# A change to a kernel

A Trainium2 kernel in raw Bass. Each change is traced through the code before it is run; then its result is given, and at the end why.

## The inputs

From the reference program:

~~~python
kernel_name = 'mk_adj_seq_d1_adj_r2_a7f8b7'
~~~

The reference program's inputs, by name, type and shape:

~~~text
x: float32 [8, 1024, 256]
adj: float32 [8, 1024, 1024]
L0_gnn_Wq: float32 [256, 256]
L0_gnn_bq: float32 [256]
L0_gnn_Wk: float32 [256, 256]
L0_gnn_bk: float32 [256]
L0_gnn_Wv: float32 [256, 256]
L0_gnn_bv: float32 [256]
L0_gnn_Wo: float32 [256, 256]
L0_gnn_bo: float32 [256]
L0_gnn_gamma: float32 [256]
L0_gnn_beta: float32 [256]
~~~

## The kernel

This version passes the check below.

~~~python
from contextlib import ExitStack
import concourse.bass as bass
from concourse import mybir
F32 = mybir.dt.float32
F32R = mybir.dt.float32r
ALU = mybir.AluOpType
ACT = mybir.ActivationFunctionType
P = 128
B, N, D, H = 8, 1024, 256, 8
DK = D // H
DC = D // P
SCALE = float(DK) ** -0.5
LN_EPS = 1e-05
ADJ_MIN = 1e-08
NEVER = 3.0e38
HALVES = 2
TOK = N // HALVES
TT = TOK // P
OUTS = 6
QT = 2
PAIR = QT * P
PAIRS = B * N // PAIR
PPB = N // PAIR
UNITS = H * QT
QUADS = 2
QH = H // QUADS
KT = N // P
HK = KT // 2
AHEAD = 2
LSLOTS = 4
GROUPS = P // DK
K_PART = [0, 1, 0, 1]
Q_PART = [0, 0, 1, 1]
PV_STEPS = {2: (0,), 3: (1,), 4: (2,), 5: (3,), 6: (4,), 7: (5,), 8: (6, 7)}
INV_STEP = 1
OUT_STEP = 10
RING = 3
USES = []
for _j in range(UNITS):
    USES.append(("a", _j))
    if _j % 8 == INV_STEP:
        USES.append(("inv", 1 - _j // 8))
    if _j - OUT_STEP in range(QT):
        USES.append(("out", _j - OUT_STEP))
    USES.append(("b", _j))
assert len(USES) % RING == 0 and (USES.index(("out", 1)) - USES.index(("out", 0))) == RING
SCALAR_TAKES_A = (6, 14)
def unit(j):
    return 2 * (j // 4) + j % 2, (j % 4) // 2
def evacuator(use):
    return "vector" if use[0] == "a" and use[1] not in SCALAR_TAKES_A else "scalar"
def evacuated(use, engine):
    return sum(x[0] in "ab" and evacuator(x) == engine for x in USES[:USES.index(use) + 1])
VECTOR_EVACS = evacuated(USES[-1], "vector")
SCALAR_EVACS = evacuated(USES[-1], "scalar")
def bank_of(use):
    return USES.index(use) % RING
def graph_attention(nc, x, xT, adj, wqT, wkT, wvT, woT, bq, bk, bv, bo, gamma, beta, out):
    x_rows = x.rearrange("b t d -> (b t) d")
    adj_rows = adj.rearrange("b q k -> (b q) k")
    out_rows = out.rearrange("b t d -> (b t) d")
    q_dram = nc.dram_tensor("q_parts", (2 * D, B * N), F32, kind="Internal").ap()
    k_dram = nc.dram_tensor("k_parts", (2 * D, B * N), F32, kind="Internal").ap()
    v_dram = nc.dram_tensor("v_scratch", (B * N, D), F32, kind="Internal").ap()
    q_store = q_dram.rearrange("(l m p) t -> p m l t", l=2, m=DC)
    k_store = k_dram.rearrange("(l m p) t -> p m l t", l=2, m=DC)
    with ExitStack() as ctx:
        def sb(name, shape, dt=F32, scope=ctx):
            return scope.enter_context(nc.sbuf_tensor(name, shape, dt))
        def sem(name):
            return ctx.enter_context(nc.semaphore(name))
        ident = sb("ident", [P, P])
        bq_col = sb("bq_col", [P, DC])
        bqs_col = sb("bqs_col", [P, DC])
        bk_col = sb("bk_col", [P, DC])
        bv_row = sb("bv_row", [P, D])
        bo_row = sb("bo_row", [P, D])
        gamma_row = sb("gamma_row", [P, D])
        beta_row = sb("beta_row", [P, D])
        wo = sb("wo", [P, DC, D])
        minus_half = sb("minus_half", [P, QT])
        k_stack = sb("k_stack", [P, H, N], F32R)
        q_stack = [sb(f"q_stack{q}", [P, QH, PAIR], F32R) for q in range(QUADS)]
        v_sb = sb("v_sb", [P, KT, D])
        adj_in = [sb(f"adj_in{t}", [P, N]) for t in range(QT)]
        log_adj = [sb(f"log_adj{t}", [P, N]) for t in range(QT)]
        neg_logits = [sb(f"neg_logits{s}", [P, N]) for s in range(LSLOTS)]
        neg_max = [sb(f"neg_max{s}", [P, 1]) for s in range(LSLOTS)]
        probs = [sb(f"probs{s}", [P, N]) for s in range(2)]
        row_sum = [sb(f"row_sum{q}", [P, QT, QH]) for q in range(QUADS)]
        inv_sum = [sb(f"inv_sum{q}", [P, QT, QH]) for q in range(QUADS)]
        inv_wide = [sb(f"inv_wide{q}", [P, QT, QH, DK]) for q in range(QUADS)]
        inv_bcast = [sb(f"inv_bcast{q}", [P, PAIR]) for q in range(QUADS)]
        attn_T = [sb(f"attn_T{q}", [P, PAIR]) for q in range(QUADS)]
        x_bo = sb("x_bo", [P, QT, D])
        resid = sb("resid", [P, QT, D])
        stats = sb("stats", [P, QT, 6])
        mean_var = sb("mean_var", [P, QT, 2])
        rstd = sb("rstd", [P, 2, QT])
        normed = sb("normed", [P, QT, D])
        with ExitStack() as early:
            w_raw = [sb(f"w_raw{i}", [P, DC, D], F32, early) for i in range(3)]
            w_hi = [sb(f"w_hi{i}", [P, DC, D], F32R, early) for i in range(3)]
            w_lo = [sb(f"w_lo{i}", [P, DC, D], F32R, early) for i in range(3)]
            xT_in = [sb(f"xT_in{h}", [P, DC, TOK], F32, early) for h in range(HALVES)]
            x_hi = [sb(f"x_hi{h}", [P, DC, TOK], F32R, early) for h in range(HALVES)]
            x_lo = [sb(f"x_lo{h}", [P, DC, TOK], F32R, early) for h in range(HALVES)]
            k_out = [sb(f"k_out{h}", [P, DC, 2, TOK], F32R, early) for h in range(HALVES)]
            q_out = [sb(f"q_out{h}", [P, DC, 2, TOK], F32R, early) for h in range(HALVES)]
            v_out = [sb(f"v_out{h}", [P, TT, D], F32, early) for h in range(HALVES)]
        probs_T = [sb(f"probs_T{q}", [P, QH, KT, PAIR]) for q in range(QUADS)]
        with nc.psum_tensor("proj", [P, OUTS, TOK], F32) as proj:
            pass
        score = [ctx.enter_context(nc.psum_tensor(f"score{s}", [P, N], F32)) for s in range(2)]
        ring = [ctx.enter_context(nc.psum_tensor(f"ring{s}", [P, TOK], F32)) for s in range(RING)]
        attn = ctx.enter_context(nc.psum_tensor("attn", [P, TOK], F32))
        weights_in = sem("weights_in")
        consts_in = sem("consts_in")
        ident_ready = sem("ident_ready")
        bias_scaled = sem("bias_scaled")
        w_hi_ready = sem("w_hi_ready")
        w_lo_ready = sem("w_lo_ready")
        xT_loaded = [sem(f"xT_loaded{h}") for h in range(HALVES)]
        x_hi_ready = sem("x_hi_ready")
        x_lo_ready = sem("x_lo_ready")
        proj_ready = sem("proj_ready")
        proj_hi_done = sem("proj_hi_done")
        proj_done = sem("proj_done")
        stored = [sem(f"stored{h}") for h in range(HALVES)]
        k_loaded = [sem(f"k_loaded{i}") for i in range(H // 2)]
        q_loaded = [sem(f"q_loaded{q}") for q in range(QUADS)]
        v_loaded = sem("v_loaded")
        adj_loaded = [sem(f"adj_loaded{t}") for t in range(QT)]
        x_loaded = sem("x_loaded")
        adj_clipped = sem("adj_clipped")
        log_adj_ready = sem("log_adj_ready")
        scores_ready = sem("scores_ready")
        logits_ready = sem("logits_ready")
        probs_ready = sem("probs_ready")
        half_a_ready = sem("half_a_ready")
        half_b_ready = sem("half_b_ready")
        vector_evac = sem("vector_evac")
        scalar_evac = sem("scalar_evac")
        inv_ready = sem("inv_ready")
        inv_widened = sem("inv_widened")
        pv_done = sem("pv_done")
        inv_broadcast = sem("inv_broadcast")
        inv_copied = sem("inv_copied")
        attn_ready = sem("attn_ready")
        out_proj_ready = sem("out_proj_ready")
        x_bo_ready = sem("x_bo_ready")
        resid_ready = sem("resid_ready")
        bn_step = sem("bn_step")
        stats_ready = sem("stats_ready")
        ln_step = sem("ln_step")
        normed_ready = sem("normed_ready")
        out_stored = sem("out_stored")
        def over_steps(eng, body):
            body(0, True, False)
            with eng.Fori(1, B - 1) as b:
                body(b, False, False)
            body(B - 1, False, True)
        def over_pairs(eng, body):
            body(0, False, True, True)
            with eng.Fori(1, PAIRS - 1) as g:
                body(g, True, True, True)
            body(PAIRS - 1, True, True, False)
            body(PAIRS, True, False, False)
        def at(eng, value):
            return value if isinstance(value, int) else eng.to_reg(value)
        block = ctx.enter_context(nc.Block())
        @block.sync
        def _(sp):
            for i, w in enumerate((wkT, wqT, wvT)):
                sp.dma_start(w_raw[i][:], w.rearrange("(c p) n -> p c n", p=P)).then_inc(weights_in, 16)
            def load_xT(b, h):
                sp.dma_start(xT_in[h][:], xT.rearrange("b (c p) t -> p b c t", p=P)
                             [:, bass.ds(b, 1), :, h * TOK:(h + 1) * TOK].rearrange("p o c t -> p (o c) t")).then_inc(xT_loaded[h], 16)
            for h in range(HALVES):
                load_xT(0, h)
            sp.dma_start(bq_col[:], bq).then_inc(consts_in, 16)
            sp.dma_start(bk_col[:], bk).then_inc(consts_in, 16)
            for row, vec in ((bv_row, bv), (bo_row, bo), (gamma_row, gamma), (beta_row, beta)):
                sp.dma_start(row[:], vec.partition_broadcast(P)).then_inc(consts_in, 16)
            sp.dma_start(wo[:], woT.rearrange("(c p) n -> p c n", p=P)).then_inc(consts_in, 16)
            def load_k(i, b):
                for gr in range(GROUPS):
                    row = K_PART[gr] * D + 2 * i * DK
                    sp.dma_start(k_stack[gr * DK:(gr + 1) * DK, 2 * i:2 * i + 2, :].bitcast(F32),
                                 k_dram[row:row + 2 * DK, bass.ds(b * N, N)]
                                 .rearrange("(h d) t -> d h t", h=2)).then_inc(k_loaded[i], 16)
            def load_q(q, g):
                for gr in range(GROUPS):
                    row = Q_PART[gr] * D + q * P
                    sp.dma_start(q_stack[q][gr * DK:(gr + 1) * DK, :, :].bitcast(F32),
                                 q_dram[row:row + P, bass.ds(g * PAIR, PAIR)]
                                 .rearrange("(h d) t -> d h t", h=QH)).then_inc(q_loaded[q], 16)
            def load_v(b):
                sp.dma_start(v_sb[:], v_dram[bass.ds(b * N, N), :]
                             .rearrange("(k p) d -> p k d", p=P)).then_inc(v_loaded, 16)
            def load_adj(t, g):
                sp.dma_start(adj_in[t][:], adj_rows[bass.ds(g * PAIR + t * P, P), :]).then_inc(adj_loaded[t], 16)
            def project(b, first, last):
                for h in range(HALVES):
                    n = HALVES * b + h
                    if not last:
                        sp.wait_ge(weights_in, 16 * 3)
                        sp.wait_ge(x_hi_ready, n + 1)
                        sp.wait_ge(x_lo_ready, n + 1)
                        load_xT(b + 1, h)
                    elif h == 0:
                        for t in range(QT):
                            load_adj(t, 0)
                    else:
                        for half in range(HALVES):
                            sp.wait_ge(stored[half], 16 * 5)
                        load_k(0, 0)
                        load_q(0, 0)
                    for dst, src, done in ((k_store, k_out[h], 2), (q_store, q_out[h], 4)):
                        count = at(sp, OUTS * n + done)
                        sp.wait_ge(weights_in, 16 * 3)
                        sp.wait_ge(proj_done, count)
                        for m in range(DC):
                            sp.dma_start(dst[:, m, :, bass.ds(n * TOK, TOK)],
                                         src[:, m].bitcast(F32)).then_inc(stored[h], 16)
                    count = at(sp, OUTS * n + OUTS)
                    sp.wait_ge(weights_in, 16 * 3)
                    sp.wait_ge(proj_done, count)
                    sp.dma_start(v_dram[bass.ds(n * TOK, TOK), :].rearrange("(k p) d -> p k d", p=P),
                                 v_out[h][:]).then_inc(stored[h], 16)
            over_steps(sp, project)
            for i in range(1, H // 2):
                load_k(i, 0)
            load_q(1, 0)
            load_v(0)
            for h in range(HALVES):
                sp.wait_ge(stored[h], 16 * 5 * B)
            for t in range(QT):
                count = at(sp, t + 1)
                sp.wait_ge(weights_in, 16 * 3)
                sp.wait_ge(log_adj_ready, count)
                load_adj(t, 1)
            def attend(g, batch, new_batch, last_of_batch, more, more_adj):
                if last_of_batch and more:
                    count = at(sp, UNITS * g + 4)
                    sp.wait_ge(weights_in, 16 * 3)
                    sp.wait_ge(scores_ready, count)
                    load_k(0, batch + 1)
                if more:
                    count = at(sp, UNITS * g + 8)
                    sp.wait_ge(weights_in, 16 * 3)
                    sp.wait_ge(scores_ready, count)
                    load_q(0, g + 1)
                    if last_of_batch:
                        load_k(1, batch + 1)
                if new_batch:
                    count = at(sp, QUADS * g)
                    sp.wait_ge(weights_in, 16 * 3)
                    sp.wait_ge(pv_done, count)
                    load_v(batch)
                if last_of_batch and more:
                    count = at(sp, UNITS * g + 12)
                    sp.wait_ge(weights_in, 16 * 3)
                    sp.wait_ge(scores_ready, count)
                    load_k(2, batch + 1)
                if not (isinstance(g, int) and g == 0):
                    count = at(sp, QT * g)
                    sp.wait_ge(weights_in, 16 * 3)
                    sp.wait_ge(resid_ready, count)
                sp.dma_start(x_bo[:], x_rows[bass.ds(g * PAIR, PAIR), :]
                             .rearrange("(s p) d -> p s d", p=P)).then_inc(x_loaded, 16)
                if more:
                    count = at(sp, UNITS * g + 16)
                    sp.wait_ge(weights_in, 16 * 3)
                    sp.wait_ge(scores_ready, count)
                    load_q(1, g + 1)
                    if last_of_batch:
                        load_k(3, batch + 1)
                if more_adj:
                    for t in range(QT):
                        count = at(sp, QT * g + QT + t + 1)
                        sp.wait_ge(weights_in, 16 * 3)
                        sp.wait_ge(log_adj_ready, count)
                        load_adj(t, g + 2)
                if not (isinstance(g, int) and g == 0):
                    store_out(g - 1)
            def store_out(g):
                count = at(sp, g + 1)
                sp.wait_ge(weights_in, 16 * 3)
                sp.wait_ge(normed_ready, count)
                sp.dma_start(out_rows[bass.ds(g * PAIR, PAIR), :].rearrange("(s p) d -> p s d", p=P),
                             normed[:]).then_inc(out_stored, 16)
            def batch_of_pairs(b, first, last):
                g = PPB * b
                attend(g, b, not first, False, True, True)
                attend(g + 1, b, False, False, True, True)
                attend(g + 2, b, False, False, True, not last)
                attend(g + 3, b, False, True, not last, not last)
            over_steps(sp, batch_of_pairs)
            store_out(PAIRS - 1)
            sp.wait_ge(out_stored, 16 * PAIRS)
        @block.tensor
        def _(pe):
            pe.wait_ge(w_hi_ready, 3)
            pe.wait_ge(w_lo_ready, 3)
            def project(b, first, last):
                for h in range(HALVES):
                    n = HALVES * b + h
                    pe.wait_ge(x_hi_ready, n + 1)
                    pe.wait_ge(x_lo_ready, n + 1)
                    for i, w in ((0, 0), (1, 0), (2, 1), (3, 1)):
                        if not (first and h == 0):
                            pe.wait_ge(proj_done, OUTS * (n - 1) + i + 1)
                        m = i % DC
                        terms = [(wp, xp, c) for c in range(DC)
                                 for wp, xp in ((w_hi, x_hi), (w_hi, x_lo), (w_lo, x_hi))]
                        for s, (wp, xp, c) in enumerate(terms):
                            mm = nc.tensor.matmul(proj[:, i, :], wp[w][:, c, m * P:(m + 1) * P], xp[h][:, c, :],
                                                  start=(s == 0), stop=(s == len(terms) - 1))
                        mm.then_inc(proj_ready, 1)
                    for i in (4, 5):
                        if not (first and h == 0):
                            pe.wait_ge(proj_done, OUTS * (n - 1) + i + 1)
                        for half in range(2):
                            t = 2 * (i - 4) + half
                            terms = [(xp, wp, c) for c in range(DC)
                                     for xp, wp in ((x_hi, w_hi), (x_lo, w_hi), (x_hi, w_lo))]
                            for s, (xp, wp, c) in enumerate(terms):
                                mm = nc.tensor.matmul(proj[:, i, half * D:(half + 1) * D],
                                                      xp[h][:, c, t * P:(t + 1) * P], wp[2][:, c, :],
                                                      start=(s == 0), stop=(s == len(terms) - 1))
                        mm.then_inc(proj_ready, 1)
            over_steps(pe, project)
            pe.wait_ge(proj_done, OUTS * HALVES * B)
            pe.wait_ge(ident_ready, 1)
            pe.wait_ge(consts_in, 16 * 7)
            def scores(g, j, first):
                head, t = unit(j)
                quad = j // 8
                if j % 8 == 0:
                    pe.wait_ge(q_loaded[quad], 16 * GROUPS * (g + 1))
                if j % 4 == 0:
                    pe.wait_ge(k_loaded[j // 4], 16 * GROUPS * ((g >> 2) + 1))
                if not (first and j < 2):
                    pe.wait_ge(logits_ready, UNITS * g + j - 1)
                for n in range(2):
                    mm = nc.tensor.matmul(score[j % 2][:, n * TOK:(n + 1) * TOK],
                                          q_stack[quad][:, head % QH, t * P:(t + 1) * P],
                                          k_stack[:, head, n * TOK:(n + 1) * TOK], start=True, stop=True)
                mm.then_inc(scores_ready, 1)
            def ring_free(g, use, first):
                i = USES.index(use)
                before = USES[(i - RING) % len(USES)]
                pairs_back = 1 if i < RING else 0
                if first and (pairs_back or before[0] == "out" or before == ("inv", 1)):
                    return
                if before[0] == "out":
                    pe.wait_ge(resid_ready, QT * (g - 1) + before[1] + 1)
                elif before[0] == "inv":
                    pe.wait_ge(inv_copied, QUADS * g + 1 - before[1])
                elif evacuator(before) == "vector":
                    pe.wait_ge(vector_evac, VECTOR_EVACS * (g - pairs_back) + evacuated(before, "vector"))
                else:
                    pe.wait_ge(scalar_evac, SCALAR_EVACS * (g - pairs_back) + evacuated(before, "scalar"))
            def transposes(g, j, half, first):
                use = ("ab"[half], j)
                ring_free(g, use, first)
                bank = ring[bank_of(use)]
                for k in range(HK):
                    kt = half * HK + k
                    mm = nc.tensor.transpose(bank[:, k * P:(k + 1) * P],
                                             probs[j % 2][:, kt * P:(kt + 1) * P], ident[:])
                mm.then_inc(half_b_ready if half else half_a_ready, 1)
            def values(g, quad, kts, first):
                if kts[0] == 0:
                    last = ("b", 8 * quad + 7)
                    pe.wait_ge(vector_evac, VECTOR_EVACS * g + evacuated(last, "vector"))
                    pe.wait_ge(scalar_evac, SCALAR_EVACS * g + evacuated(last, "scalar"))
                    pe.wait_ge(v_loaded, 16 * ((g >> 2) + 1))
                    if not (first and quad == 0):
                        pe.wait_ge(attn_ready, QUADS * g + quad)
                for kt in kts:
                    for hh in range(QH):
                        head = QH * quad + hh
                        mm = nc.tensor.matmul(attn[hh * DK:(hh + 1) * DK, 0:PAIR],
                                              v_sb[:, kt, head * DK:(head + 1) * DK],
                                              probs_T[quad][:, hh, kt, :], start=(kt == 0), stop=(kt == KT - 1))
                if kts[-1] == KT - 1:
                    mm.then_inc(pv_done, 1)
            def broadcast_inverse(g, quad):
                pe.wait_ge(inv_widened, QUADS * g + quad + 1)
                for t in range(QT):
                    mm = nc.tensor.matmul(ring[bank_of(("inv", quad))][:, t * P:(t + 1) * P],
                                          inv_wide[quad][:, t, :, :].rearrange("p h d -> p (h d)"),
                                          ident[:], start=True, stop=True)
                mm.then_inc(inv_broadcast, 1)
            def output_projection(g, t):
                if t == 0:
                    pe.wait_ge(attn_ready, QUADS * g + QUADS)
                for quad in range(QUADS):
                    mm = nc.tensor.matmul(ring[bank_of(("out", t))][:, 0:D], attn_T[quad][:, t * P:(t + 1) * P],
                                          wo[:, quad, :], start=(quad == 0), stop=(quad == QUADS - 1))
                mm.then_inc(out_proj_ready, 1)
            for j in range(AHEAD):
                scores(0, j, True)
            def attend(g, has_prev, has_cur, has_next):
                first = not has_prev
                if not has_cur:
                    pe.wait_ge(vector_evac, VECTOR_EVACS * g)
                    pe.wait_ge(scalar_evac, SCALAR_EVACS * g)
                for j in range(UNITS):
                    if has_cur:
                        if j + AHEAD < UNITS:
                            scores(g, j + AHEAD, first)
                        elif has_next:
                            scores(g + 1, j + AHEAD - UNITS, False)
                        pe.wait_ge(probs_ready, UNITS * g + j + 1)
                        transposes(g, j, 0, first)
                    if j == 0 and has_prev:
                        values(g - 1, 0, PV_STEPS[8], False)
                    if 2 <= j < 8 and has_prev:
                        values(g - 1, 1, PV_STEPS[j], False)
                    if j == 8 and has_prev:
                        values(g - 1, 1, PV_STEPS[8], False)
                    if j >= 10 and has_cur:
                        values(g, 0, PV_STEPS[j - 8], first)
                    if j == INV_STEP and has_prev:
                        if has_cur:
                            ring_free(g, ("inv", 1), False)
                        broadcast_inverse(g - 1, 1)
                    if j == 8 + INV_STEP and has_cur:
                        ring_free(g, ("inv", 0), first)
                        broadcast_inverse(g, 0)
                    if j - OUT_STEP in range(QT) and has_prev:
                        if has_cur or j > OUT_STEP:
                            ring_free(g, ("out", j - OUT_STEP), first)
                        output_projection(g - 1, j - OUT_STEP)
                    if has_cur:
                        transposes(g, j, 1, first)
            over_pairs(pe, attend)
        @block.scalar
        def _(act):
            nc.scalar.preload_act_table_set("natural_log_exp_and_others")
            for i in range(3):
                if i == 0:
                    act.wait_ge(weights_in, 16 * 3)
                nc.scalar.activation(w_hi[i][:], w_raw[i][:], ACT.Copy,
                                     scale=SCALE if i == 1 else 1.0).then_inc(w_hi_ready, 1)
            def split_x(b, h):
                n = HALVES * b + h
                act.wait_ge(xT_loaded[h], 16 * (b + 1))
                nc.scalar.activation(x_hi[h][:], xT_in[h][:], ACT.Copy).then_inc(x_hi_ready, 1)
            split_x(0, 0)
            act.wait_ge(consts_in, 16 * 7)
            act.wait_ge(bias_scaled, 1)
            def project(b, first, last):
                for h in range(HALVES):
                    n = HALVES * b + h
                    if h == 0 or not last:
                        if not (first and h == 0):
                            act.wait_ge(proj_ready, OUTS * n)
                        split_x(b + h, 1 - h)
                    if not first:
                        act.wait_ge(stored[h], 16 * 5 * b)
                    for i, (dst, bias) in enumerate(((k_out, bk_col), (k_out, bk_col), (q_out, bqs_col), (q_out, bqs_col))):
                        act.wait_ge(proj_ready, OUTS * n + i + 1)
                        m = i % DC
                        nc.scalar.activation(dst[h][:, m, 0, :], proj[:, i, :], ACT.Identity,
                                             bias=bias[:, m:m + 1]).then_inc(proj_hi_done, 1)
            over_steps(act, project)
            def log_adjacency(g, t):
                act.wait_ge(adj_clipped, QT * g + t + 1)
                nc.scalar.activation(log_adj[t][:], adj_in[t][:], ACT.Ln).then_inc(log_adj_ready, 1)
            def exponential(g, j):
                head, t = unit(j)
                act.wait_ge(logits_ready, UNITS * g + j + 1)
                nc.scalar.activation(probs[j % 2][:], neg_logits[j % LSLOTS][:], ACT.Exp,
                                     bias=neg_max[j % LSLOTS][:], scale=-1.0,
                                     accum_out=row_sum[j // 8][:, t, head % QH:head % QH + 1]
                                     ).then_inc(probs_ready, 1)
            for t in range(QT):
                log_adjacency(0, t)
            exponential(0, 0)
            for h in range(HALVES):
                act.wait_ge(stored[h], 16 * 5 * B)
            def copy_inverse(g, quad):
                act.wait_ge(inv_broadcast, QUADS * g + quad + 1)
                nc.scalar.copy(inv_bcast[quad][:], ring[bank_of(("inv", quad))][:, 0:PAIR]).then_inc(inv_copied, 1)
            def attend(g, has_prev, has_cur, has_next):
                for j in range(UNITS):
                    if has_next and j == 12:
                        act.wait_ge(logits_ready, UNITS * g + 14)
                        log_adjacency(g + 1, 0)
                    if has_next and j == 14:
                        act.wait_ge(logits_ready, UNITS * g + 16)
                        log_adjacency(g + 1, 1)
                    if has_cur:
                        if j + 1 < UNITS:
                            exponential(g, j + 1)
                        elif has_next:
                            exponential(g + 1, 0)
                        head, t = unit(j)
                        if j % 8 == 0 and has_prev:
                            act.wait_ge(pv_done, QUADS * g + j // 8 - 1)
                    if j == INV_STEP and has_prev:
                        copy_inverse(g - 1, 1)
                    if j == 8 + INV_STEP and has_cur:
                        copy_inverse(g, 0)
                    if has_cur:
                        for half in range(2):
                            use = ("ab"[half], j)
                            if evacuator(use) == "scalar":
                                act.wait_ge(half_b_ready if half else half_a_ready, UNITS * g + j + 1)
                                nc.scalar.copy(probs_T[j // 8][:, head % QH, half * HK:(half + 1) * HK, t * P:(t + 1) * P],
                                               ring[bank_of(use)][:, :].rearrange("p (k q) -> p k q", k=HK)
                                               ).then_inc(scalar_evac, 1)
            over_pairs(act, attend)
        @block.vector
        def _(dve):
            for i in range(3):
                dve.wait_ge(w_hi_ready, i + 1)
                nc.vector.scalar_tensor_tensor(w_lo[i][:], w_raw[i][:], SCALE if i == 1 else 1.0,
                                               w_hi[i][:].bitcast(F32), ALU.mult, ALU.subtract).then_inc(w_lo_ready, 1)
            def split_x(b, h):
                n = HALVES * b + h
                dve.wait_ge(x_hi_ready, n + 1)
                nc.vector.tensor_tensor(x_lo[h][:], xT_in[h][:], x_hi[h][:].bitcast(F32),
                                        ALU.subtract).then_inc(x_lo_ready, 1)
            split_x(0, 0)
            dve.wait_ge(consts_in, 16 * 7)
            nc.vector.tensor_scalar(bqs_col[:], bq_col[:], SCALE, None, ALU.mult).then_inc(bias_scaled, 1)
            dve.wait_ge(bias_scaled, 1)
            def project(b, first, last):
                for h in range(HALVES):
                    n = HALVES * b + h
                    if h == 0 or not last:
                        if not (first and h == 0):
                            dve.wait_ge(proj_ready, OUTS * n)
                        split_x(b + h, 1 - h)
                    if not first:
                        dve.wait_ge(stored[h], 16 * 5 * b)
                    for i, (dst, bias) in enumerate(((k_out, bk_col), (k_out, bk_col), (q_out, bqs_col), (q_out, bqs_col))):
                        dve.wait_ge(proj_hi_done, 4 * n + i + 1)
                        m = i % DC
                        nc.vector.scalar_tensor_tensor(dst[h][:, m, 1, :], proj[:, i, :], bias[:, m:m + 1],
                                                       dst[h][:, m, 0, :].bitcast(F32), ALU.add,
                                                       ALU.subtract).then_inc(proj_done, 1)
                    for i in (4, 5):
                        dve.wait_ge(proj_ready, OUTS * n + i + 1)
                        t = 2 * (i - 4)
                        nc.vector.tensor_tensor(v_out[h][:, t:t + 2, :],
                                                proj[:, i, :].rearrange("p (s d) -> p s d", s=2),
                                                bv_row[:].unsqueeze(1).broadcast_to([P, 2, D]),
                                                ALU.add).then_inc(proj_done, 1)
            over_steps(dve, project)
            def logits(g, j):
                head, t = unit(j)
                if j in (0, 2):
                    dve.wait_ge(log_adj_ready, QT * g + t + 1)
                count = at(dve, UNITS * g + j + 1)
                dve.wait_ge(bias_scaled, 1)
                dve.wait_ge(scores_ready, count)
                nc.vector.tensor_tensor_reduce(neg_logits[j % LSLOTS][:], score[j % 2][:], log_adj[t][:], -1.0,
                                               NEVER, ALU.add, ALU.min,
                                               neg_max[j % LSLOTS][:]).then_inc(logits_ready, 1)
            for j in range(AHEAD):
                logits(0, j)
            for h in range(HALVES):
                dve.wait_ge(stored[h], 16 * 5 * B)
            def inverse(g, quad):
                dve.wait_ge(probs_ready, UNITS * g + 8 * quad + 8)
                nc.vector.reciprocal(inv_sum[quad][:], row_sum[quad][:]).then_inc(inv_ready, 1)
            def normalise(g, quad):
                dve.wait_ge(pv_done, QUADS * g + quad + 1)
                dve.wait_ge(inv_copied, QUADS * g + quad + 1)
                nc.vector.tensor_tensor(attn_T[quad][:], attn[:, 0:PAIR], inv_bcast[quad][:],
                                        ALU.mult).then_inc(attn_ready, 1)
            def residual(g, t, first):
                dve.wait_ge(out_proj_ready, QT * g + t + 1)
                if t == 0:
                    dve.wait_ge(x_bo_ready, g + 1)
                    if not first:
                        dve.wait_ge(normed_ready, g)
                nc.vector.tensor_tensor(resid[:, t, :], ring[bank_of(("out", t))][:, 0:D], x_bo[:, t, :],
                                        ALU.add).then_inc(resid_ready, 1)
            def statistics(g):
                for t in range(QT):
                    dve.wait_ge(resid_ready, QT * g + t + 1)
                    nc.vector.bn_stats(stats[:, t, :], resid[:, t, :]).then_inc(bn_step, 1)
                count = at(dve, QT * g + QT)
                dve.wait_ge(bias_scaled, 1)
                dve.wait_ge(bn_step, count)
                for t in range(QT):
                    nc.vector.bn_aggr(mean_var[:, t, :], stats[:, t, :]).then_inc(stats_ready, 1)
            def attend(g, has_prev, has_cur, has_next):
                for j in range(UNITS):
                    if has_cur:
                        if j + AHEAD < UNITS:
                            logits(g, j + AHEAD)
                        elif has_next:
                            logits(g + 1, j + AHEAD - UNITS)
                    if has_cur:
                        head, t = unit(j)
                        for half in range(2):
                            use = ("ab"[half], j)
                            if j % 8 == 0 and has_prev and half == 0:
                                dve.wait_ge(pv_done, QUADS * g + j // 8 - 1)
                            if evacuator(use) == "vector":
                                dve.wait_ge(half_b_ready if half else half_a_ready, UNITS * g + j + 1)
                                nc.vector.tensor_copy(probs_T[j // 8][:, head % QH, half * HK:(half + 1) * HK, t * P:(t + 1) * P],
                                                      ring[bank_of(use)][:, :].rearrange("p (k q) -> p k q", k=HK)
                                                      ).then_inc(vector_evac, 1)
                    if j == 0 and has_prev:
                        normalise(g - 1, 0)
                    if j == 8 and has_prev:
                        normalise(g - 1, 1)
                    if j % 8 == 7 and has_cur:
                        inverse(g, j // 8)
                    if j - OUT_STEP in range(QT) and has_prev:
                        residual(g - 1, j - OUT_STEP, isinstance(g, int) and g == 1)
                    if j == OUT_STEP + QT and has_prev:
                        statistics(g - 1)
            over_pairs(dve, attend)
        @block.gpsimd
        def _(pool):
            nc.gpsimd.memset(ident[:], 0.0).then_inc(ln_step, 1)
            pool.wait_ge(ln_step, 1)
            nc.gpsimd.affine_select(out=ident[:], in_=ident[:], compare_op=ALU.not_equal, fill=1.0, base=0,
                                    pattern=[[-1, P]], channel_multiplier=1).then_inc(ident_ready, 1)
            nc.gpsimd.memset(minus_half[:], -0.5).then_inc(ln_step, 1)
            pool.wait_ge(ln_step, 2)
            pool.wait_ge(consts_in, 16 * 7)
            def clip(g):
                for t in range(QT):
                    count = at(pool, 16 * (g + 1))
                    pool.wait_ge(consts_in, 16 * 7)
                    pool.wait_ge(adj_loaded[t], count)
                    nc.gpsimd.tensor_scalar(adj_in[t][:], adj_in[t][:], ADJ_MIN, None, ALU.max).then_inc(adj_clipped, 1)
            clip(0)
            def layer_norm(g, first):
                steps = 4
                base = 2 + steps * g
                count = at(pool, QT * g + QT)
                pool.wait_ge(consts_in, 16 * 7)
                pool.wait_ge(stats_ready, count)
                nc.gpsimd.tensor_scalar(rstd[:, 0, :], mean_var[:, :, 1], LN_EPS, None, ALU.add).then_inc(ln_step, 1)
                pool.wait_ge(ln_step, base + 1)
                nc.gpsimd.tensor_tensor(rstd[:, 1, :], rstd[:, 0, :], minus_half[:], ALU.pow).then_inc(ln_step, 1)
                if not first:
                    pool.wait_ge(out_stored, 16 * g)
                count = at(pool, base + 2)
                pool.wait_ge(consts_in, 16 * 7)
                pool.wait_ge(ln_step, count)
                for t in range(QT):
                    ins = nc.gpsimd.tensor_scalar(normed[:, t, :], resid[:, t, :], mean_var[:, t, 0:1], rstd[:, 1, t:t + 1],
                                                  ALU.subtract, ALU.mult)
                ins.then_inc(ln_step, 1)
                pool.wait_ge(ln_step, base + 3)
                nc.gpsimd.tensor_tensor(normed[:], normed[:], gamma_row[:].unsqueeze(1).broadcast_to([P, QT, D]),
                                        ALU.mult).then_inc(ln_step, 1)
                pool.wait_ge(ln_step, base + 4)
                nc.gpsimd.tensor_tensor(normed[:], normed[:], beta_row[:].unsqueeze(1).broadcast_to([P, QT, D]),
                                        ALU.add).then_inc(normed_ready, 1)
            def widen(g, quad):
                count = at(pool, QUADS * g + quad + 1)
                pool.wait_ge(consts_in, 16 * 7)
                pool.wait_ge(inv_ready, count)
                nc.gpsimd.tensor_copy(inv_wide[quad][:], inv_sum[quad][:].unsqueeze(3)
                                      .broadcast_to([P, QT, QH, DK])).then_inc(inv_widened, 1)
            def attend(g, has_prev, has_cur, has_next):
                if has_next:
                    clip(g + 1)
                if has_cur:
                    widen(g, 0)
                if has_prev:
                    layer_norm(g - 1, isinstance(g, int) and g == 1)
                if has_cur:
                    pool.wait_ge(x_loaded, 16 * (g + 1))
                    nc.gpsimd.tensor_tensor(x_bo[:], x_bo[:], bo_row[:].unsqueeze(1).broadcast_to([P, QT, D]),
                                            ALU.add).then_inc(x_bo_ready, 1)
                    widen(g, 1)
            over_pairs(pool, attend)
def kernel(x, adj, L0_gnn_Wq, L0_gnn_bq, L0_gnn_Wk, L0_gnn_bk, L0_gnn_Wv, L0_gnn_bv, L0_gnn_Wo, L0_gnn_bo,
           L0_gnn_gamma, L0_gnn_beta):
    import numpy as np
    import concourse.bacc as bacc
    from concourse.bass_utils import run_bass_kernel_spmd
    nc = bacc.Bacc("TRN2", target_bir_lowering=False, num_devices=1)
    arrays = {
        "x": x, "xT": np.swapaxes(x, 1, 2), "adj": adj,
        "wqT": np.transpose(L0_gnn_Wq), "wkT": np.transpose(L0_gnn_Wk),
        "wvT": np.transpose(L0_gnn_Wv), "woT": np.transpose(L0_gnn_Wo),
        "bq": np.transpose(np.reshape(L0_gnn_bq, (DC, P))), "bk": np.transpose(np.reshape(L0_gnn_bk, (DC, P))), "bv": L0_gnn_bv, "bo": L0_gnn_bo,
        "gamma": L0_gnn_gamma, "beta": L0_gnn_beta,
    }
    arrays = {name: np.ascontiguousarray(a) for name, a in arrays.items()}
    args = {name: nc.dram_tensor(name, a.shape, mybir.dt.from_np(a.dtype), kind="ExternalInput").ap()
            for name, a in arrays.items()}
    out = nc.dram_tensor("out", x.shape, F32, kind="ExternalOutput").ap()
    graph_attention(nc, out=out, **args)
    r = run_bass_kernel_spmd(nc, [arrays], core_ids=[0])
    return r.results[0]["out"]
~~~

## The check

Each version is built for the chip and then run in the instruction-level simulator with its race detector on. The run must end, and the outputs must be finite and agree with the reference within bounds. A version can fail by a data race, a semaphore race, a deadlock, NaN or inf, wrong values, a read of memory that it has not written, or a refusal by the build. The simulator fills memory that was never written with NaN and refuses most reads of bytes that still belong to an earlier tile. The race detector takes semaphore waits and drains, with what follows from them, as order. Queue order serves between TensorE's matmuls and transposes, except in the row-tile case below; on another engine it does not order a compute instruction's write after an earlier compute instruction's read, whatever the distance. It also counts as data races, when nothing orders them, two engines on one PSUM bank and 32-partition quadrant, reads included; two matmuls from different row tiles of one tiling mode into one bank and quadrant; and two Pool instructions in which different Q7 cores both read or both write the same 16 partitions, the cores being counted from each operand's start partition. A wait on an engine's compute instruction covers its earlier compute instructions. Most reads of SBUF or PSUM bytes last written under another tensor's name are refused, padding included.

## Change 1, to the kernel above

~~~diff
--- before.py
+++ after.py
@@ -31,20 +31,21 @@
 GROUPS = P // DK
 K_PART = [0, 1, 0, 1]
 Q_PART = [0, 0, 1, 1]
-PV_STEPS = {2: (0,), 3: (1,), 4: (2,), 5: (3,), 6: (4,), 7: (5,), 8: (6, 7)}
-INV_STEP = 1
+HALF = UNITS // QUADS
+INV_STEP = 5
 OUT_STEP = 10
+assert HALF == KT
 RING = 3
 USES = []
 for _j in range(UNITS):
     USES.append(("a", _j))
-    if _j % 8 == INV_STEP:
-        USES.append(("inv", 1 - _j // 8))
+    if _j % HALF == INV_STEP:
+        USES.append(("inv", 1 - _j // HALF))
     if _j - OUT_STEP in range(QT):
         USES.append(("out", _j - OUT_STEP))
     USES.append(("b", _j))
 assert len(USES) % RING == 0 and (USES.index(("out", 1)) - USES.index(("out", 0))) == RING
-SCALAR_TAKES_A = (6, 14)
+SCALAR_TAKES_A = (1, 8)
 def unit(j):
     return 2 * (j // 4) + j % 2, (j % 4) // 2
 def evacuator(use):
@@ -81,7 +82,7 @@
         minus_half = sb("minus_half", [P, QT])
         k_stack = sb("k_stack", [P, H, N], F32R)
         q_stack = [sb(f"q_stack{q}", [P, QH, PAIR], F32R) for q in range(QUADS)]
-        v_sb = sb("v_sb", [P, KT, D])
+        v_sb = [sb(f"v_sb{q}", [P, KT, P]) for q in range(QUADS)]
         adj_in = [sb(f"adj_in{t}", [P, N]) for t in range(QT)]
         log_adj = [sb(f"log_adj{t}", [P, N]) for t in range(QT)]
         neg_logits = [sb(f"neg_logits{s}", [P, N]) for s in range(LSLOTS)]
@@ -129,7 +130,7 @@
         stored = [sem(f"stored{h}") for h in range(HALVES)]
         k_loaded = [sem(f"k_loaded{i}") for i in range(H // 2)]
         q_loaded = [sem(f"q_loaded{q}") for q in range(QUADS)]
-        v_loaded = sem("v_loaded")
+        v_loaded = [sem(f"v_loaded{q}") for q in range(QUADS)]
         adj_loaded = [sem(f"adj_loaded{t}") for t in range(QT)]
         x_loaded = sem("x_loaded")
         adj_clipped = sem("adj_clipped")
@@ -195,9 +196,9 @@
                     sp.dma_start(q_stack[q][gr * DK:(gr + 1) * DK, :, :].bitcast(F32),
                                  q_dram[row:row + P, bass.ds(g * PAIR, PAIR)]
                                  .rearrange("(h d) t -> d h t", h=QH)).then_inc(q_loaded[q], 16)
-            def load_v(b):
-                sp.dma_start(v_sb[:], v_dram[bass.ds(b * N, N), :]
-                             .rearrange("(k p) d -> p k d", p=P)).then_inc(v_loaded, 16)
+            def load_v(q, b):
+                sp.dma_start(v_sb[q][:], v_dram[bass.ds(b * N, N), q * P:(q + 1) * P]
+                             .rearrange("(k p) d -> p k d", p=P)).then_inc(v_loaded[q], 16)
             def load_adj(t, g):
                 sp.dma_start(adj_in[t][:], adj_rows[bass.ds(g * PAIR + t * P, P), :]).then_inc(adj_loaded[t], 16)
             def project(b, first, last):
@@ -232,7 +233,8 @@
             for i in range(1, H // 2):
                 load_k(i, 0)
             load_q(1, 0)
-            load_v(0)
+            for q in range(QUADS):
+                load_v(q, 0)
             for h in range(HALVES):
                 sp.wait_ge(stored[h], 16 * 5 * B)
             for t in range(QT):
@@ -241,6 +243,11 @@
                 sp.wait_ge(log_adj_ready, count)
                 load_adj(t, 1)
             def attend(g, batch, new_batch, last_of_batch, more, more_adj):
+                if new_batch:
+                    count = at(sp, QUADS * g - 1)
+                    sp.wait_ge(weights_in, 16 * 3)
+                    sp.wait_ge(pv_done, count)
+                    load_v(0, batch)
                 if last_of_batch and more:
                     count = at(sp, UNITS * g + 4)
                     sp.wait_ge(weights_in, 16 * 3)
@@ -257,7 +264,7 @@
                     count = at(sp, QUADS * g)
                     sp.wait_ge(weights_in, 16 * 3)
                     sp.wait_ge(pv_done, count)
-                    load_v(batch)
+                    load_v(1, batch)
                 if last_of_batch and more:
                     count = at(sp, UNITS * g + 12)
                     sp.wait_ge(weights_in, 16 * 3)
@@ -336,8 +343,8 @@
             pe.wait_ge(consts_in, 16 * 7)
             def scores(g, j, first):
                 head, t = unit(j)
-                quad = j // 8
-                if j % 8 == 0:
+                quad = j // HALF
+                if j % HALF == 0:
                     pe.wait_ge(q_loaded[quad], 16 * GROUPS * (g + 1))
                 if j % 4 == 0:
                     pe.wait_ge(k_loaded[j // 4], 16 * GROUPS * ((g >> 2) + 1))
@@ -371,21 +378,20 @@
                     mm = nc.tensor.transpose(bank[:, k * P:(k + 1) * P],
                                              probs[j % 2][:, kt * P:(kt + 1) * P], ident[:])
                 mm.then_inc(half_b_ready if half else half_a_ready, 1)
-            def values(g, quad, kts, first):
-                if kts[0] == 0:
-                    last = ("b", 8 * quad + 7)
+            def values(g, quad, kt, first):
+                if kt in (0, HK):
+                    last = ("b" if kt else "a", HALF * quad + HALF - 1)
                     pe.wait_ge(vector_evac, VECTOR_EVACS * g + evacuated(last, "vector"))
                     pe.wait_ge(scalar_evac, SCALAR_EVACS * g + evacuated(last, "scalar"))
-                    pe.wait_ge(v_loaded, 16 * ((g >> 2) + 1))
-                    if not (first and quad == 0):
-                        pe.wait_ge(attn_ready, QUADS * g + quad)
-                for kt in kts:
-                    for hh in range(QH):
-                        head = QH * quad + hh
-                        mm = nc.tensor.matmul(attn[hh * DK:(hh + 1) * DK, 0:PAIR],
-                                              v_sb[:, kt, head * DK:(head + 1) * DK],
-                                              probs_T[quad][:, hh, kt, :], start=(kt == 0), stop=(kt == KT - 1))
-                if kts[-1] == KT - 1:
+                if kt == 0:
+                    pe.wait_ge(v_loaded[quad], 16 * ((g >> 2) + 1))
+                    if not first:
+                        pe.wait_ge(attn_ready, QUADS * g + quad - 1)
+                for hh in range(QH):
+                    mm = nc.tensor.matmul(attn[hh * DK:(hh + 1) * DK, quad * PAIR:(quad + 1) * PAIR],
+                                          v_sb[quad][:, kt, hh * DK:(hh + 1) * DK],
+                                          probs_T[quad][:, hh, kt, :], start=(kt == 0), stop=(kt == KT - 1))
+                if kt == KT - 1:
                     mm.then_inc(pv_done, 1)
             def broadcast_inverse(g, quad):
                 pe.wait_ge(inv_widened, QUADS * g + quad + 1)
@@ -416,19 +422,15 @@
                             scores(g + 1, j + AHEAD - UNITS, False)
                         pe.wait_ge(probs_ready, UNITS * g + j + 1)
                         transposes(g, j, 0, first)
-                    if j == 0 and has_prev:
-                        values(g - 1, 0, PV_STEPS[8], False)
-                    if 2 <= j < 8 and has_prev:
-                        values(g - 1, 1, PV_STEPS[j], False)
-                    if j == 8 and has_prev:
-                        values(g - 1, 1, PV_STEPS[8], False)
-                    if j >= 10 and has_cur:
-                        values(g, 0, PV_STEPS[j - 8], first)
+                    if j < HALF and has_prev:
+                        values(g - 1, 1, j, isinstance(g, int) and g == 1)
+                    if j >= HALF and has_cur:
+                        values(g, 0, j - HALF, first)
                     if j == INV_STEP and has_prev:
                         if has_cur:
                             ring_free(g, ("inv", 1), False)
                         broadcast_inverse(g - 1, 1)
-                    if j == 8 + INV_STEP and has_cur:
+                    if j == HALF + INV_STEP and has_cur:
                         ring_free(g, ("inv", 0), first)
                         broadcast_inverse(g, 0)
                     if j - OUT_STEP in range(QT) and has_prev:
@@ -476,7 +478,7 @@
                 act.wait_ge(logits_ready, UNITS * g + j + 1)
                 nc.scalar.activation(probs[j % 2][:], neg_logits[j % LSLOTS][:], ACT.Exp,
                                      bias=neg_max[j % LSLOTS][:], scale=-1.0,
-                                     accum_out=row_sum[j // 8][:, t, head % QH:head % QH + 1]
+                                     accum_out=row_sum[j // HALF][:, t, head % QH:head % QH + 1]
                                      ).then_inc(probs_ready, 1)
             for t in range(QT):
                 log_adjacency(0, t)
@@ -491,7 +493,7 @@
                     if has_next and j == 12:
                         act.wait_ge(logits_ready, UNITS * g + 14)
                         log_adjacency(g + 1, 0)
-                    if has_next and j == 14:
+                    if has_next and j == 15:
                         act.wait_ge(logits_ready, UNITS * g + 16)
                         log_adjacency(g + 1, 1)
                     if has_cur:
@@ -500,18 +502,18 @@
                         elif has_next:
                             exponential(g + 1, 0)
                         head, t = unit(j)
-                        if j % 8 == 0 and has_prev:
-                            act.wait_ge(pv_done, QUADS * g + j // 8 - 1)
+                        if j % HALF == 0 and has_prev:
+                            act.wait_ge(pv_done, QUADS * g + j // HALF - 1)
                     if j == INV_STEP and has_prev:
                         copy_inverse(g - 1, 1)
-                    if j == 8 + INV_STEP and has_cur:
+                    if j == HALF + INV_STEP and has_cur:
                         copy_inverse(g, 0)
                     if has_cur:
                         for half in range(2):
                             use = ("ab"[half], j)
                             if evacuator(use) == "scalar":
                                 act.wait_ge(half_b_ready if half else half_a_ready, UNITS * g + j + 1)
-                                nc.scalar.copy(probs_T[j // 8][:, head % QH, half * HK:(half + 1) * HK, t * P:(t + 1) * P],
+                                nc.scalar.copy(probs_T[j // HALF][:, head % QH, half * HK:(half + 1) * HK, t * P:(t + 1) * P],
                                                ring[bank_of(use)][:, :].rearrange("p (k q) -> p k q", k=HK)
                                                ).then_inc(scalar_evac, 1)
             over_pairs(act, attend)
@@ -573,7 +575,7 @@
             def normalise(g, quad):
                 dve.wait_ge(pv_done, QUADS * g + quad + 1)
                 dve.wait_ge(inv_copied, QUADS * g + quad + 1)
-                nc.vector.tensor_tensor(attn_T[quad][:], attn[:, 0:PAIR], inv_bcast[quad][:],
+                nc.vector.tensor_tensor(attn_T[quad][:], attn[:, quad * PAIR:(quad + 1) * PAIR], inv_bcast[quad][:],
                                         ALU.mult).then_inc(attn_ready, 1)
             def residual(g, t, first):
                 dve.wait_ge(out_proj_ready, QT * g + t + 1)
@@ -603,19 +605,19 @@
                         head, t = unit(j)
                         for half in range(2):
                             use = ("ab"[half], j)
-                            if j % 8 == 0 and has_prev and half == 0:
-                                dve.wait_ge(pv_done, QUADS * g + j // 8 - 1)
+                            if j % HALF == 0 and has_prev and half == 0:
+                                dve.wait_ge(pv_done, QUADS * g + j // HALF - 1)
                             if evacuator(use) == "vector":
                                 dve.wait_ge(half_b_ready if half else half_a_ready, UNITS * g + j + 1)
-                                nc.vector.tensor_copy(probs_T[j // 8][:, head % QH, half * HK:(half + 1) * HK, t * P:(t + 1) * P],
+                                nc.vector.tensor_copy(probs_T[j // HALF][:, head % QH, half * HK:(half + 1) * HK, t * P:(t + 1) * P],
                                                       ring[bank_of(use)][:, :].rearrange("p (k q) -> p k q", k=HK)
                                                       ).then_inc(vector_evac, 1)
                     if j == 0 and has_prev:
                         normalise(g - 1, 0)
                     if j == 8 and has_prev:
                         normalise(g - 1, 1)
-                    if j % 8 == 7 and has_cur:
-                        inverse(g, j // 8)
+                    if j % HALF == HALF - 1 and has_cur:
+                        inverse(g, j // HALF)
                     if j - OUT_STEP in range(QT) and has_prev:
                         residual(g - 1, j - OUT_STEP, isinstance(g, int) and g == 1)
                     if j == OUT_STEP + QT and has_prev:
~~~

### Trace

1. The diff in order.
 - Constants: `PV_STEPS` goes; `HALF = 8`; `INV_STEP` 1 to 5; `SCALAR_TAKES_A` (6, 14) to (1, 8); `USES` is reordered.
 - `v_sb` and `v_loaded` split per quad; `load_v(q, b)`; first loads; in `attend` on sync, `load_v(0, batch)` moves to the head behind `pv_done >= 2g-1`, and `load_v(1, batch)` keeps `2g`.
 - `values`: one `kt` per step, two-stage evacuation waits, `attn` columns by quad, wait on `attn_ready` lowered by one.
 - PE `attend`: quad 1 at j 0..7 of the next pair, quad 0 at j 8..15.
 - Scalar: second `log_adjacency` at j 15. Vector: `normalise` reads the quad's columns. The rest renames 8 to `HALF`.

2. `USES`. j=0: a0,b0 (0,1). j=1: a1,b1 (2,3). j=2: 4,5. j=3: 6,7. j=4: 8,9. j=5: a5 10, inv1 11, b5 12. j=6: 13,14. j=7: 15,16. j=8: 17,18. j=9: 19,20. j=10: a 21, out0 22, b 23. j=11: a 24, out1 25, b 26. j=12: 27,28. j=13: a13 29, inv0 30, b13 31. j=14: 32,33. j=15: 34,35. Length 36, divisible by 3; out indices differ by 3. Both asserts hold. `HALF == KT` is 8 == 8.

3. `ring_free` for every special predecessor. Users of inv1 (11): index 14, b6, waits `inv_copied >= 2g+1-1 = 2g`: copies through pair g-1 number 2g, which includes inv1 of g-1. Users of inv0 (30): index 33, b14, waits 2g+1, pair g's first copy. out0 (22): followed by out1 (25), waiting `resid_ready >= 2(g-1)+1`. out1 (25): followed by b12 (28), waiting 2(g-1)+2. For the first pair, inv1 and out are skipped. When first, inv1's own use is absent, so b6's predecessor bank was last read by index 8, a4. The skipped wait drops ordering on a4's evacuation by the vector. Does anything else order it? b5 (12) waits on b3's... index 9, b4, scalar. a6 (13) waits on index 10, a5, a vector copy: `vector_evac` of a5 is after a4's, and a wait covers earlier instructions. a6 precedes b6 on PE. Closed. For out: b12 (28) with out1, out0 absent; the bank's last user is index 19, a9 (vector). a11 (24) waits on a10 (21), vector, later than a9. Closed.

4. The same at the last trip, `body(PAIRS, True, False, False)`: PE waits for all evacuations of pair 31, then only `broadcast_inverse(31,1)` at j=5 on bank 11%3=2, and out0 bank 1, out1 bank 1 with a `resid_ready` wait. Bank 2's last user is index 35, b15 by scalar, covered. Index 34, a15, bank 1, covered.

5. Does the scalar evacuation order match? Vector takes a except a1 and a8; scalar takes all b plus a1, a8. `evacuated` counts in USES order; each engine emits in that order. VECTOR_EVACS 14, SCALAR_EVACS 18. Ring waits on these are recomputed.

6. `values(g,0,...)` at j=8, kt=0 waits for a7 (vector) and, through `evacuated(("a",7),"scalar")`, scalar evacuations up to b6. Is that enough? kt 0..3 reads `probs_T[0][:, hh, 0:4, :]`, written by all a halves: a0,a2..a7 vector, a1 scalar. Covered. At kt=4, b7: scalar, covered. Quad 1 at next pair's j=0: `last` a15 of g-1; then j=4 b15. Counts use g-1 with VECTOR_EVACS*(g-1)+.... Right.
 PE deadlock? At j=8, a7's copy is needed; PE issued a7 at j=7. Scalar at j=7 does exponential(8), then b7. Fine. b6's copy waits on half_b of j=6, issued. At j=0 of g+1: vector does logits(g,2), a0, then normalise(g-1,0); a15 was copied before. Good.

7. `probs_T` overwritten. Vector and scalar at j=0 wait `pv_done >= 2g-1`, before writing probs_T[0] of g: pv_done for pair g-1 quad 0 is the (2(g-1)+1) = 2g-1 th. That matmul is at PE j=15 of g-1. Vector's j=8: `2g`, quad 1 of g-1, whose last kt is at PE j=7 of g. PE's kt=7 comes after a7 is transposed and before b7. Its waits are already satisfied by earlier evacuations. Then transposes b7 need ring space: index 16 waits index 13, a6 vector. All earlier. a8 (17) waits index 14, b6. No cycle. Scalar also waits at j=8, after `exponential(g, 9)`. exponential(9) writes `probs[1]`; its former reader is j=7's transposes.

8. Does exponential overwrite probs safely? `exponential(g, j+1)` waits only `logits_ready >= 16g+j+2`. probs[(j+1)%2] was read by transposes of j-1 (a and b). Order used: scalar has awaited b(j-1)'s `half_b_ready` for its copy, as all b are scalar's. That precedes exponential(j+1). Still holds; unchanged.

9. `neg_logits` slot reuse: logits(j+2) writes slot (j+2)%4, last read by exponential j-2. Vector needs an ordering with exponential(j-2). At vector iteration j, before it logits(j+2): vector had waited half_a of j-1 if vector evacuated a(j-1), and PE's a(j-1) follows `probs_ready >= 16g+j`, covering exponential(j-1). When a(j-1) is scalar's (j=2 or 9), the latest vector wait is half_a of j-2, which follows probs_ready of j-2. Covers exponential(j-2) exactly. Closed. Transitively the score bank: scores(j) waits logits j-2; fine.

10. `row_sum`: exponential of g's quad 0 (j=0..7) writes row_sum[0], read by inverse(g-1,0) at vector j=7. exponential(g,0) waits `logits_ready` 16g+1, done by vector iteration j=14 of g-1, after inverse at j=7; a wait covers earlier instructions. Quad 1: inverse(g-1,1) at vector j=15 after the evacuations; exponential(g,8) waits logits 8, issued at j=6 of g. Fine.
 `inv_sum[0]` rewrite by inverse(g,0) against widen(g-1,0): normalise(g-1,0) awaited inv_copied, which follows broadcast and widen. inverse(g,1) at j=15 follows normalise(g-1,1) at j=8. Fine.
 `inv_wide`: widen(g,0) on Pool waits inv_ready 2g+1, from vector j=7 of g; the reader broadcast(g-1,0) completed before inv_copied of g-1, which vector awaited at j=0. widen(g,1) similarly.

11. `inv_bcast[1]` written by copy_inverse(g-1,1) at j=5 of g: waits inv_broadcast 2g. Prior reader normalise(g-2,1) was vector j=8 of g-1. PE broadcast(g-1,1) waits inv_widened, which followed inverse(g-1,1) after that normalise. Ordered. `inv_bcast[0]` at j=13 of g: reader normalise(g-1,0) at vector j=0 precedes inverse(g,0) j=7. Ordered.

12. PSUM `attn`: a single 2 KiB bank, 512 columns; quad 0 columns 0..255, quad 1 256..511. Engines may not share a bank and quadrant unordered. Vector normalise(g-1,0) runs at j=0 of g, reading columns 0..255. PE starts values(g-1,1,kt=0) at j=0 of g. Its wait: `values(g-1,1,...)` with g'=g-1: `attn_ready >= 2g'+1-1 = 2g'`, which is normalise(g'-1,1), not normalise(g',0). Does another wait order normalise(g',0) before that matmul? Evacuation of a15 of g' on vector precedes normalise(g',0) at vector j=0 of g. So PE matmuls of quad 1 write the bank in all four quadrants while vector reads it; disjoint columns do not help. The Trainium skill's PSUM page states a collision is by bank × quadrant, not by address, and that disjoint columns still collide. normalise(g',0) waits only `pv_done >= 2g'+1`, satisfied after PE's j=15 of g'.

13. Could a later PE wait close it? Suspicion: kt=0 at j=0 follows PE `transposes(g,0,0)`, preceded by `probs_ready >= 16g+1` and ring_free of a0 (index 33, b14, scalar). exponential(g,0) waits logits(g,0), at vector j=14 of g-1; all before normalise. scores(g,2) waits logits_ready 16g+1. None covers normalise. Likewise quad 0 at j=8: `attn_ready >= 2g-1`, i.e. normalise(g-1,0), while normalise(g-1,1) at vector j=8 also reads the bank. It is unordered with values(g,0,0) onward.

14. Accumulation bits. Matmul quad 1 kt=0 start=True clears the bank's bits after quad 0 finished; quad 0 at pair g starts after quad 1 stopped. Groups never interleave, so sums survive.

15. Remaining. `load_v(0)` waits pv_done 2g-1, quad 0 of g-1 finished: safe; g ≥ 4. `load_v(1)` needs 2g, reached at PE j=7 of g, after its scores 8 wait; no cycle. First flag with g'=0, quad 1 passes `first` at g == 1. log_adjacency(1) at j=15 follows logits 16, issued vector j=13.

16. The forecast: normalise on VectorE against PV matmuls on TensorE in the single `attn` bank, unordered on every pair, should be reported as a bank conflict. Values and ring waits otherwise trace clean.

Verdict before the run: it fails with a data race (chance of passing: 4 in 100).

### Result

The version failed with a data race.

~~~text
PsumBankConflict: PSUM bank conflict (core 0): DVE READ(attn) and the earlier PE WRITE(attn) both use PSUM bank 7, partitions 0-31, and nothing orders them: the earlier instruction is PE instruction #973 and engine DVE is only synchronized with PE instructions through #972.
Prior Instruction I-1503 :  PE Matmult wait:S[attn_ready]>=R[PE_tmp_1500] out=[dt.float32@attn_set+256:[[512, 32], [1, 256]]] in=[dt.float32@probs_T1_set:[[8192, 128], [1, 256]], dt.float32@v_sb1_set:[[1024, 128], [1, 32]]] start_tensor_calc=True stop_tensor_calc=False tile_size=(128, 32) tile_position=(0, 0) 
Current Instruction I-3005 : DVE TensorTensor wait:S[inv_copied]>=R[DVE_tmp_3001] out=[dt.float32@attn_T0_set:[[256, 128], [1, 256]]] in=[dt.float32@attn_set:[[512, 128], [1, 256]], dt.float32@inv_bcast0_set:[[256, 128], [1, 256]]] op=AluOpType.mult  update:S[attn_ready]++1
~~~

## Trying a fix

Step 12 found this fault: I-1503 is quad 1's first matmul (`attn_set+256`, `probs_T1`), PE #973, and I-3005 is `normalise` of quad 0 on bank 7. DVE is synchronized only through #972. Step 13's quad 0 case needs the same higher count.

~~~diff
--- before.py
+++ after.py
@@ -386,6 +386,6 @@
                 if kt == 0:
                     pe.wait_ge(v_loaded[quad], 16 * ((g >> 2) + 1))
-                    if not first:
-                        pe.wait_ge(attn_ready, QUADS * g + quad - 1)
+                    if not (first and quad == 0):
+                        pe.wait_ge(attn_ready, QUADS * g + quad)
                 for hh in range(QH):
                     mm = nc.tensor.matmul(attn[hh * DK:(hh + 1) * DK, quad * PAIR:(quad + 1) * PAIR],
~~~

Each group's first matmul now waits for the preceding `normalise`, so bank 7 passes whole between engines. The new risk is deadlock: at j 0 and 8, PE has already issued `scores(j + 2)` and the a half, the previous group is finished, and `copy_inverse` ran at j 13 or 5, so VectorE can reach `normalise`. Pair 0 needs count 1 for quad 1 and none for quad 0. No space changes; a second hidden fault remains the smaller risk. Chance of passing: 92 in 100.

The patched version passed the check.

The run confirms the higher count for both quads together, quad 0's share not being tested alone; the patched version was not run on a chip. The patch cures the fault and keeps the schedule. It gives up each `normalise` overlapping the next group's first matmuls. Starting groups a step later would still need the wait. "PE has already issued `scores(j + 2)` and the a half" is false in the last trip: `has_cur` is False, so PE issues neither, and VectorE needs neither before `normalise`.

## Why change 1 failed

The deciding rule, in the check's text and the Trainium skill's PSUM page, is that bank and 32-partition quadrant count, not columns. Before change 1 the `attn` lines were protected by a wait for `attn_ready` at `QUADS * g + quad`, skipped only for the first pair's quad 0, so each group's first matmul followed the latest `normalise`. A chip can be harmed too, where the two overlap in time: the skill page says such a collision raises an error and mostly corrupts the reads.

The trace in hindsight. The forecast was right. Steps 12 and 13 decided it. Step 15 is false where it says "quad 1 passes `first` at g == 1": `over_pairs` gives Python integers only for 0, `PAIRS - 1` and `PAIRS`, that is 0, 31 and 32, so at g = 1 the index is the loop's and `first` is False; in the failing version the wait is then `attn_ready >= 0`. Step 12 is false where it says that `normalise(g',0)` waits only on `pv_done`: it also waits for `inv_copied >= 2g'+1`, which follows the broadcast at PE's j = 13 of g' and so orders nothing later. Step 6 slips in its pair index: at j = 0 of g+1 the vector engine does `logits(g+1,2)` and `normalise(g,0)`. Step 13's "onward" is too wide: the PE wait `attn_ready >= 2g` in `output_projection(g-1,0)` at j = 10 orders the quad-0 matmuls from kt = 3, so only kt 0 to 2 are unordered. The finding is untouched. The second unordered pair in step 13, quad 0 at j = 8 against `normalise(g-1,1)`, is not in the message and was not run separately; in the patched version it is closed by `attn_ready >= 2g`.

To carry over. When accumulators of two engines' overlapping work are moved to separate columns of one PSUM bank, check that every access by one engine to that bank and quadrant is still ordered, directly or through other waits, against each access by the other engine, because disjoint columns give no separation.
